# A change to a kernel

A Trainium2 kernel in raw Bass. Each change is traced through the code before it is run; then its result is given, and at the end why.

## The inputs

From the reference program:

~~~python
kernel_name = 'mk_flamingo_gated_d2_seqx_r4_423b48'
~~~

The reference program's inputs, by name, type and shape:

~~~text
x: float32 [8, 256, 512]
ctx_2048: float32 [8, 256, 512]
mask_BxS2_bk0: bool [8, 256]
g_xattn: float32 [2]
g_ffn: float32 [2]
L0_xattn_ssm_kernel: float32 [32, 512]
L0_xattn_D: float32 [32]
L0_ffn_w1: float32 [1408, 512]
L0_ffn_w2: float32 [1408, 512]
L0_ffn_w3: float32 [512, 1408]
L1_ffn_w1: float32 [2048, 512]
L1_ffn_w2: float32 [2048, 512]
L1_ffn_w3: float32 [512, 2048]
~~~

## The kernel

This version passes the check below. Parts that the changes do not touch are left out, as marked.

~~~python
from contextlib import ExitStack
import concourse.bass as bass
from concourse import mybir
ALU = mybir.AluOpType
ACT = mybir.ActivationFunctionType
F32 = mybir.dt.float32
# ... lines 7 to 12 stand in the diff
QMAX = 127.0
TINY = 1e-5
LN_EPS = 1e-5
NEG = -1e30
USCALE = 256.0
GSIZE = 64
def at(v, off, dims):
    return bass.AP(v.tensor, v.offset + off, [v.ap[0]] + dims)
def flamingo_two_layers(nc, xc, cx, ctxt_in, ctx_in, mask, g_xattn, g_ffn, taps_in, dskip, a_w, b_w, out):
    NT = xc.shape[0]
    L = xc.shape[2]
    B, C = ctx_in.shape[0], ctx_in.shape[1]
    H = taps_in.shape[0]
    E = C // H
    LB = L // P
    HALVES = C // P
    FA = a_w.shape[2] // LB
    FB = b_w.shape[2] // LB
    JA, JB = FA // P, FB // P
    G = 2
    NP = 36
    EX = 12
    SLOTS = 40
    NKV = LB * G * B * NP
    NCX = LB * G * B * EX
    TAP = taps_in.shape[1]
    AW = LB * FA
    AC = AW // 4
    BCH = 1024
    NBC = 3 * LB * FB // BCH
    PERW = NBC // 3
    NCB = FB // 512
    NGX, NGH = L // GSIZE, FB // GSIZE
    SC = 1.0 / float(L) ** 0.5
    CA = [(0, 512), (512, 512), (1024, 384)]
    UPA = [(2, 3), (0, 1), (4, 5)]
    CONV_ORDER = (2, 3, 0, 1)
    assert L == 512 and C == 256 and E == 8 and B == 8 and NT == H // G == B * HALVES and FA == 1408 and FB == 2048
    with ExitStack() as ctx:
# ... lines 52 to 55 left out
        x_sb = sb("x_sb", [P, NT, L])
        ident = sb("ident", [P, P])
# ... lines 58 to 75 left out
        d_first = sb("d_first", [P, 2 * G])
# ... lines 77 to 81 left out
        R_C = 8448
        R_F = R_C + 8192
        R_B = R_F + 10240
        R_M = R_B + 12288
        SPACE = R_M + 4608
        arena = sb("phase_space", [P, SPACE])
        def view(off, shape, dt=F32):
            n = 1
            for s in shape:
                n *= s
            words = n if dt == F32 else n // 2
            v = arena[:, off:off + words]
            if dt != F32:
                v = v.bitcast(dt)
            if len(shape) == 1:
                return v
            names = "abcd"[:len(shape)]
            return v.rearrange(f"p ({' '.join(names)}) -> p {' '.join(names)}", **dict(zip(names, shape)))
        a_wT = [view(R_A, [LB, FA], BF16), view(R_A + AW // 2, [LB, FA], BF16), view(R_A + AW, [JA, L], BF16)]
        a_flat = [view(R_A + w * AW // 2, [AW], BF16) for w in range(3)]
        kp_sb = view(R_A, [TAP])[0:H, :]
        kv = [view(R_C + k * NKV, [LB, G, B * NP]) for k in range(2)]
        cx_sb = [view(R_C + 2 * NKV + k * NCX, [NCX]) for k in range(2)]
        ctxT = view(R_C, [B, LB, C])
        prod = [[view(R_F + (2 * k + hh) * 32 * SLOTS, [32 * SLOTS]) for hh in range(G)] for k in range(2)]
        toep = [view(R_C + 2 * NKV + 2 * NCX + k * G * L, [G, L]) for k in range(2)]
# ... lines 108 to 113 stand in the diff
        fa_ti = [view(R_F + 2816 + k * FA // 2, [FA], BF16) for k in range(2)]
        fa_hT = [view(R_F + 4224 + k * FA // 2, [JA, P], BF16) for k in range(2)]
        fa_s = [view(R_F + 5632 + k * 512, [512]) for k in range(2)]
        fa_xh = [view(R_F + 6656 + k * L, [L]) for k in range(2)]
        fa_q = [view(R_F + 7680 + k * L, [L]) for k in range(2)]
        fa_qi = [view(R_F + 8704 + k * L // 2, [L], BF16) for k in range(2)]
        fa_qT = [view(R_F + 9216 + k * L // 2, [LB, P], BF16) for k in range(4)]
        b_wT = [view(R_B, [LB, FB], FP16), view(R_B + LB * FB // 2, [LB, FB], FP16),
                view(R_B + LB * FB, [JB, L], FP16)]
        b_flat = view(R_B, [3 * LB * FB], FP16)
        b_in = [view(R_B + AW + k * BCH, [BCH]) for k in range(6)] + [view(R_M + k * BCH, [BCH]) for k in range(4)]
        at_neg = view(R_M + 2048, [B, C])
        mask_u8 = view(R_M + 4096, [B * C // 2], BF16).bitcast(U8)
        at_xT = [view(R_A + k * L, [LB, P]) for k in range(2)]
        at_v = [view(R_A + 1024 + k * C, [C]) for k in range(4)]
        at_p = [view(R_A + 2048 + k * C, [C]) for k in range(4)]
        at_pT = [view(R_A + 3072 + k * C, [HALVES, P]) for k in range(2)]
        at_mem = [view(off, [HALVES, L]) for off in (R_A + 3584, R_A + 4608, R_B + AW + 4 * BCH, R_F + 1024, R_F + 2048, R_F + 4096,
                                                     R_A + 6656, R_F + 3072)]
        at_xh = fa_xh
        fb_h = [view(R_F + k * FB, [FB]) for k in range(2)]
        fb_s = [view(R_F + 4096 + k * 512, [512]) for k in range(2)]
        fb_xh = [view(R_F + 5120 + k * L, [L]) for k in range(2)]
        fb_gx = [view(R_F + 6144 + k * 4 * NGX, [4, NGX]) for k in range(2)]
        fb_gh = [view(R_F + 6208 + k * 4 * NGH, [4, NGH]) for k in range(2)]
        fb_qT = [view(R_F + 7680 + k * L, [2, LB, P], FP16) for k in range(2)]
        fb_qp = [view(R_F + 8704 + k * L, [2, L], FP16) for k in range(2)]
        fb_q = [view(R_A + 5632 + k * L, [L]) for k in range(2)]
# ... lines 142 to 145 left out
        def bank(i):
            return psum[:, i, :]
        def bank4(i):
            return psum[:, i, :].rearrange("p (k c) -> p k c", k=4)
        kpad = nc.dram_tensor("kpad", [H, TAP], F32, kind="Internal").ap()
        x2d = nc.dram_tensor("x_between", [HALVES, B, P, L], F32, kind="Internal").ap()
# ... lines 152 to 166 left out
        s_xh = sem("conv_x_normed")
        s_xt = sem("conv_x_transposed")
        s_qc = sem("conv_x_copied")
        s_kv = sem("pairs_ready")
        s_y = sem("conv_summed")
        s_prod = sem("products_ready")
        s_fold = sem("products_folded")
# ... lines 174 to 183 left out
        s_wr = sem("a_weight_rounded")
        s_ws = sem("a_weight_ternary")
# ... lines 186 to 250 left out
            nc.vector.bn_aggr(ln_ag[:, stage, n, :], ln_bn[:, stage, n % 2, :]).then_inc(s_ln[stage], 1)
        RS_STEPS = (2, 3, 3, 3)
        def ln_root(pool, stage, n):
            steps = RS_STEPS[stage]
            pool.wait_ge(s_ln[stage], 2 * n + 2)
            nc.gpsimd.tensor_scalar(ln_ve[:, stage, n:n + 1], ln_ag[:, stage, n, 1:2], LN_EPS, 1.0, ALU.add, ALU.mult
                                    ).then_inc(s_rs[stage], 1)
            if stage > 0:
                nc.gpsimd.tensor_scalar(ln_nm[:, stage, n:n + 1], ln_ag[:, stage, n, 0:1], -1.0, 1.0, ALU.mult, ALU.mult
                                        ).then_inc(s_rs[stage], 1)
            pool.wait_ge(s_rs[stage], steps * (n + 1) - 1)
            nc.gpsimd.tensor_tensor(ln_rs[:, stage, n:n + 1], ln_ve[:, stage, n:n + 1], neg_half[:, :], ALU.pow
                                    ).then_inc(s_rs[stage], 1)
        def ln_norm(pool, stage, n, dst, s_done):
            pool.wait_ge(s_rs[stage], RS_STEPS[stage] * (n + 1))
            nc.gpsimd.tensor_scalar(dst, x_sb[:, n, :], ln_nm[:, stage, n:n + 1], ln_rs[:, stage, n:n + 1],
                                    ALU.add, ALU.mult).then_inc(s_done, 1)
        def spread(row, groups):
# ... lines 269 to 281 stand in the diff
        SIGN_STEP = {3: 12, 5: 13, 6: 14, 7: 15, 8: 16, 13: 17, 15: 18}
        C_EARLY = {13: (0,), 14: (1, 2), 15: (3,)}
        C_STEP = {0: (4,), 1: (5,), 2: (6,), 3: (7,), 5: (8,), 6: (9, 10), 7: (11, 12), 8: (13, 14), 9: (15,)}
        VALID_STEP = {7: 0, 9: 1}
        NEG_STEP = {4: 0, 6: 1, 8: 2, 10: 3}
        def before(j):
            return sum(home % 8 == B_HOME[j] % 8 for home in B_HOME[:j])
        def chunk_of(v, j, size):
            return v[:, j * size:(j + 1) * size]
        with nc.Block() as block:
            @block.sync
            def _(sp):
                def load_context(n):
                    if n >= 2:
                        sp.wait_ge(s_kv, n)
                        if n == 2:
                            sp.wait_ge(s_first, 3)
                        sp.wait_ge(s_sq, n)
                    sp.dma_start(cx_sb[n % 2], cx[n]).then_inc(s_cx[n % 2], 16)
                def load_x(n):
                    sp.dma_start(x_sb[:, n, :], xc[n]).then_inc(s_xl[n], 16)
                def load_toeplitz(n):
                    if n >= 2:
                        sp.wait_ge(s_y, 2 * n - 2)
                    if n == 2:
                        sp.wait_ge(s_kpad, 16)
                    rows = (kpad if n >= 2 else taps_in)[n * G:n * G + G, :]
                    sp.dma_start(toep[n % 2], bass.AP(rows.tensor, rows.offset, [[1, P], [TAP, G], [1, L]])
                                 ).then_inc(s_tp[n % 2], 16)
                def load_first_toeplitz(hh, s_done):
# ... lines 312 to 321 stand in the diff
                    if t >= 4:
                        sp.wait_ge(f_up, 3 * (t - 4) + 3)
                    sp.dma_start_transpose(fa_qT[t % 4], fa_qi[t % 2]).then_inc(f_xT[t % 4], 16)
                def turn_hidden(t):
                    sp.wait_ge(f_ti, t + 1)
                    if t >= 2:
                        sp.wait_ge(f_dn, t - 1)
                    sp.dma_start_transpose(fa_hT[t % 2], fa_ti[t % 2]).then_inc(f_hT[t % 2], 16)
                def store_between(t):
                    sp.wait_ge(f_r, t + 1)
                    dst = x2d[t // B]
                    sp.dma_start(bass.AP(dst.tensor, dst.offset + (t % B) * 2 * E * L, [[P * L, B], [L, 2 * E], [1, L]]),
                                 x_sb[:, t, :]).then_inc(f_st[t // B], 16)
                def reload(i):
                    if i % B == 0:
                        sp.wait_ge(f_st[i // B], 16 * B)
                    sp.dma_start(x_sb[:, i, :], x2d[i // B, i % B]).then_inc(s_xl[i], 16)
                def load_b(j):
                    home = B_HOME[j]
                    if j == 0:
# ... lines 342 to 348 stand in the diff
                    if home >= 8:
                        sp.wait_ge(c_m, NT)
                    elif home in B_HOME[:j]:
                        sp.wait_ge(s_ba, max(q for q in range(j) if B_HOME[q] == home) + 1)
                    sp.dma_start(b_in[home], b_w[j // PERW][:, (j % PERW) * BCH:(j % PERW + 1) * BCH]
                                 ).then_inc(s_b[home % 8], 16)
                def load_rows(b):
                    if b == 0:
                        sp.wait_ge(s_y, 2 * NT)
                    sp.dma_start(ctxT[:, b, :, :].rearrange("p l c -> p (l c)"), ctxt_in[b]).then_inc(c_ctx[b], 16)
                def load_memory(b):
                    if b == 0:
                        sp.wait_ge(f_up, 3 * NT)
                    if b == 2:
                        sp.wait_ge(s_ba, 12)
                    if b == 3:
                        sp.wait_ge(f_r, NT)
                    sp.dma_start(at_mem[b], ctx_in[b].rearrange("(u p) l -> p u l", p=P)).then_inc(c_mem[b], 16)
                sp.dma_start(cx_sb[0][:, 0:NCX // 2], cx[0][:, 0:NCX // 2]).then_inc(s_cfirst, 16)
                load_first_toeplitz(0, s_tfirst)
                sp.dma_start(cx_sb[0][:, NCX // 2:NCX], cx[0][:, NCX // 2:NCX]).then_inc(s_cx[0], 16)
                load_x(0)
                load_first_toeplitz(1, s_tp[0])
                load_x(1)
                load_context(1)
                load_toeplitz(1)
                load_x(2)
                load_x(3)
                for n in range(NT):
                    if n + 4 < NT:
# ... lines 379 to 396 stand in the diff
                        turn_x(n + 2 - NT)
                for t in range(NT + 1):
                    if t >= 1:
                        turn_hidden(t - 1)
                    if t < NT - 2:
                        turn_x(t + 2)
                    if t >= 3:
                        store_between(t - 3)
                    if t in ROWS_FFN:
                        load_rows(ROWS_FFN[t])
                    if t in B_FFN:
                        load_b(B_FFN[t])
                    for i in RELOAD_FFN.get(t, ()):
                        reload(i)
                load_memory(0)
                reload(6)
                load_memory(1)
# ... lines 414 to 470 left out
                for part_l in range(2):
                    cols = slice(part_l * L // 2, (part_l + 1) * L // 2)
# ... lines 473 to 476 left out
            def _(pool):
                def pairs(n):
# ... lines 479 to 485 left out
                    rows = LB * G * B
                    kv_k = kv[k].rearrange("p l g c -> p (l g c)")
                    if n == 0:
                        for half in range(2):
# ... lines 490 to 492 left out
                            nc.gpsimd.tensor_tensor(at(kv_k, E + off * NP, [[NP, rows // 2], [E, 3], [1, E]]),
                                                    at(cx_sb[k], off * EX, [[EX, rows // 2], [0, 3], [1, E]]),
                                                    at(cx_sb[k], off * EX + 1, [[EX, rows // 2], [1, 3], [1, E]]), ALU.mult
                                                    ).then_inc(s_kv, 1)
                        return
                    nc.gpsimd.tensor_tensor(at(kv_k, E, [[NP, rows], [E, 3], [1, E]]),
                                            at(cx_sb[k], 0, [[EX, rows], [0, 3], [1, E]]),
                                            at(cx_sb[k], 1, [[EX, rows], [1, 3], [1, E]]), ALU.mult)
                    nc.gpsimd.tensor_tensor(at(kv_k, 32, [[NP, rows], [1, 4]]), at(cx_sb[k], 0, [[EX, rows], [1, 4]]),
                                            at(cx_sb[k], 4, [[EX, rows], [1, 4]]), ALU.mult).then_inc(s_kv, 1)
# ... lines 503 to 506 left out
                def finish_heads(n, hh):
# ... lines 508 to 511 left out
                    dst = at(res[n % 3].rearrange("p l c -> p (l c)"), hh * E, [[2 * E, LB * B], [1, E]])
                    nc.gpsimd.tensor_tensor(dst, at(pr, 0, [[SLOTS, LB * B], [1, E]]), at(pr, E, [[SLOTS, LB * B], [1, E]]),
                                            ALU.add).then_inc(s_fold3, 1)
                    pool.wait_ge(s_fold3, 2 * n + hh + 1)
                    nc.gpsimd.tensor_tensor(dst, dst, at(pr, 32, [[SLOTS, LB * B], [1, E]]), ALU.add).then_inc(s_res, 1)
# ... lines 517 to 546 left out
                nc.gpsimd.memset(ident[:, :], 0.0).then_inc(s_const, 1)
# ... lines 548 to 551 left out
                nc.gpsimd.affine_select(out=ident[:, :], in_=ident[:, :], compare_op=ALU.not_equal, fill=1.0,
# ... lines 553 to 596 left out
                        c_norm(t - (NT - 2))
                for i in range(NT):
                    if i + 2 < NT:
                        c_norm(i + 2)
                    if 6 <= i < 8:
                        b_norm(i - 6)
                    if 10 <= i < 12:
                        b_norm(i - 8)
                for n in range(NT - 1):
                    if n + 4 < NT:
                        b_norm(n + 4)
                    pool.wait_ge(g_r, n + 1)
                    pool.dma_start(out_t[(n % B) * HALVES + n // B], x_sb[:, n, :]).then_inc(g_st[n % 2], 16)
                for k in range(2):
                    pool.wait_ge(g_st[k], 16 * (NT // 2 - k))
                pool.wait_ge(f_st[1], 16 * (B + 2))
            @block.tensor
# ... lines 614 to 624 stand in the diff
                    pe.wait_ge(s_prod, freed)
                    for lb in range(LB):
                        last = nc.tensor.transpose(bank4(to)[:, lb, :], res[n % 3][:, lb, :], ident[:, :])
                    last.then_inc(s_rt, 1)
                def conv_part(n, hh, lo, li):
                    return nc.tensor.matmul(at(bank(4 * hh + lo), 0, [[64, B], [1, NP]]),
                                            toep[n % 2][:, hh, (lo - li) * P:(lo - li + 1) * P],
                                            kv[n % 2][:, li, hh, :], start=(li == 0), stop=(li == lo))
                def conv_block(n, hh, lo):
                    for li in range(lo + 1):
                        last = conv_part(n, hh, lo, li)
                    return last
                def warm_up():
                    pe.wait_ge(s_const, 2)
                    for _ in range(17):
                        nc.tensor.matmul(bank(7)[:, 0:P], ones[:, :], ones[:, :], start=True, stop=True)
                def first_conv():
# ... lines 642 to 645 left out
                    for lo, li in ((3, 0), (3, 1), (2, 0), (2, 1), (1, 0)):
                        conv_part(0, 0, lo, li)
                    pe.wait_ge(s_first, 2)
                    conv_part(0, 0, 0, 0)
                    conv_part(0, 0, 1, 1)
                    pe.wait_ge(s_sq, 2)
                    pe.wait_ge(s_first, 3)
                    pe.wait_ge(s_kv, 2)
                    conv_part(0, 0, 2, 2)
                    conv_part(0, 0, 3, 2)
                    last = conv_part(0, 0, 3, 3)
                    last.then_inc(s_y, 1)
                    turn_q(0)
                    pe.wait_ge(s_first, 4)
                    conv_block(0, 1, 3)
                    turn_q(1)
                    conv_block(0, 1, 2)
                    pe.wait_ge(s_qc, 1)
                    conv_block(0, 1, 0)
# ... lines 665 to 672 stand in the diff
                        pe.wait_ge(s_first, 6)
                    else:
# ... lines 675 to 682 stand in the diff
                    if n >= 2:
                        turn_result(n - 2, 5, 2 * n)
                    if n in TOT_STEP:
                        w = TOT_STEP[n]
                        pe.wait_ge(s_red, w + 1)
                        nc.tensor.matmul(bank(4)[:, w:w + 1], ones[:, :], tot[:, w:w + 1], start=True, stop=True
                                         ).then_inc(s_tot, 1)
                    for lo in CONV_ORDER:
                        if n in TOT_STEP and lo == 0:
                            pe.wait_ge(s_mean, 2 * TOT_STEP[n] + 1)
                        if n >= 2 and lo == 1:
                            pe.wait_ge(s_re, n - 1)
                        last = conv_block(n, 1, lo)
                    last.then_inc(s_y, 1)
                def a_chunk(t, c):
                    c0, w = CA[c]
                    if t >= 1:
                        pe.wait_ge(f_h, 3 * (t - 1) + c + 1)
                    elif c == 2:
                        pe.wait_ge(s_prod, 2 * NT)
                    else:
                        pe.wait_ge(s_prod, 2 * NT - 1)
                    for part in range(2):
                        for kk in range(LB):
                            last = nc.tensor.matmul(bank(UPA[c][part])[:, 0:w], fa_qT[t % 4][:, kk, :],
                                                    a_wT[part][:, kk, c0:c0 + w],
                                                    start=(kk == 0), stop=(kk == LB - 1))
                    last.then_inc(f_up, 1)
                def a_down_product(t):
# ... lines 712 to 716 left out
                    for c in range(JA):
                        last = nc.tensor.matmul(bank(6 + t % 2), fa_hT[t % 2][:, c, :], a_wT[2][:, c, :],
                                                start=(c == 0), stop=(c == JA - 1))
                    last.then_inc(f_dn, 1)
                def c_turn_x(i):
# ... lines 722 to 726 left out
                    for lb in range(LB):
                        last = nc.tensor.transpose(bank4(i % 2)[:, lb, :], at_xh[i % 2][:, lb * P:lb * P + P], ident[:, :])
                    last.then_inc(c_xt, 1)
                def scores(i):
# ... lines 731 to 736 left out
                    for c in range(LB):
                        last = nc.tensor.matmul(bank(2 + i % 2)[:, 0:C], at_xT[i % 2][:, c, :], ctxT[:, i % B, c, :],
                                                start=(c == 0), stop=(c == LB - 1))
                    last.then_inc(c_sc, 1)
                def turn_p(i):
# ... lines 742 to 746 left out
                    for c in range(HALVES):
                        last = nc.tensor.transpose(bank4(4)[:, c, :], at_p[i % 4][:, c * P:c * P + P], ident[:, :])
                    last.then_inc(c_pt, 1)
                def readout(i):
# ... lines 751 to 754 left out
                    elif i == 1:
                        pe.wait_ge(f_r, NT - 1)
                    for c in range(HALVES):
                        last = nc.tensor.matmul(bank(5 + i % 2), at_pT[i % 2][:, c, :], at_mem[i % B][:, c, :],
                                                start=(c == 0), stop=(c == HALVES - 1))
                    last.then_inc(c_ro, 1)
                def b_chunk(n, c):
# ... lines 762 to 764 left out
                    elif m == 0:
                        pe.wait_ge(c_xe, NT)
                    elif m == 1:
# ... lines 768 to 771 left out
                    for w in range(2):
                        for kk in range(2 * LB):
                            last = nc.tensor.matmul(bank(2 * (m % 3) + w), fb_qT[n % 2][:, kk % 2, kk // 2, :],
                                                    b_wT[w][:, kk // 2, c * 512:(c + 1) * 512],
                                                    start=(kk == 0), stop=(kk == 2 * LB - 1))
                    last.then_inc(g_up, 1)
                def b_last_down():
# ... lines 779 to 781 left out
                    for part_l in range(2):
                        cols = slice(part_l * L // 2, (part_l + 1) * L // 2)
                        for half in range(2):
                            if part_l == 0:
                                pe.wait_ge(h_T[k][half], 32 * (NT // 2))
                            for c in range(half * JB // 2, (half + 1) * JB // 2):
                                for part in range(2):
                                    last = nc.tensor.matmul(bank(6 + k if part_l == 0 else 0)[:, 0:L // 2], fb_hT[k][:, part, c, :], b_wT[2][:, c, cols],
                                                            start=(c == 0 and part == 0), stop=(c == JB - 1 and part == 1))
                        last.then_inc(g_dn, 1)
                def b_down(n):
                    k = n % 2
                    if n >= 2:
                        pe.wait_ge(g_r, n - 1)
                    elif n == 0:
                        pe.wait_ge(c_r, NT)
                    else:
                        pe.wait_ge(t_fac, 2)
                    for half in range(2):
                        pe.wait_ge(h_T[k][half], 32 * (n // 2 + 1))
                        for c in range(half * JB // 2, (half + 1) * JB // 2):
                            for part in range(2):
                                last = nc.tensor.matmul(bank(6 + k), fb_hT[k][:, part, c, :], b_wT[2][:, c, :],
                                                        start=(c == 0 and part == 0), stop=(c == JB - 1 and part == 1))
                    last.then_inc(g_dn, 1)
                warm_up()
                pe.wait_ge(s_const, 6)
                first_conv()
                for n in range(1, NT):
                    conv(n)
# ... lines 812 to 821 stand in the diff
                        turn_result(NT - 2 + t, 6 + t, 2 * NT)
                c_turn_x(0)
                c_turn_x(1)
                for i in range(NT):
                    scores(i)
                    if i == 0:
                        a_down_product(NT - 2)
                    if i >= 1:
                        turn_p(i - 1)
                    if 1 <= i < NT - 1:
                        c_turn_x(i + 1)
                    if i == 1:
                        a_down_product(NT - 1)
                    if i >= 2:
                        readout(i - 2)
                    if i == NT - 2:
                        pe.wait_ge(t_red, 1)
                        pe.wait_ge(f_r, NT)
                        nc.tensor.matmul(bank(7)[:, 0:2], ones[:, :], tot[:, 4:6], start=True, stop=True).then_inc(t_tot, 1)
# ... lines 841 to 846 left out
                readout(NT - 1)
                for n in range(NT):
                    if n >= 1:
                        pe.wait_ge(g_xT[n % 2], 16 * (n // 2 + 1))
                    for c in range(2 if n == 0 else 0, NCB):
                        b_chunk(n, c)
                    if n == 2:
                        pe.wait_ge(s_bs, NBC)
                    if 2 <= n < NT - 2:
                        b_down(n - 2)
                    if n == 2:
                        pe.wait_ge(t_red, 2)
                        pe.wait_ge(t_fac, 1)
                        nc.tensor.matmul(bank(7)[:, 2:3], ones[:, :], tot[:, 6:7], start=True, stop=True).then_inc(t_tot, 1)
                for n in range(NT - 4, NT - 1):
                    b_down(n)
                b_last_down()
            @block.scalar
# ... lines 865 to 878 stand in the diff
                    kv_0 = kv[0].rearrange("p l g c -> p (l g c)")
                    nc.scalar.activation(at(kv_0, half * rows * NP, [[NP, rows], [1, E]]),
                                         at(cx_sb[0], half * rows * EX, [[EX, rows], [1, E]]), ACT.Square).then_inc(s_sq, 1)
                def square(n):
                    act.wait_ge(s_cx[n % 2], 16 * (n // 2 + 1))
                    if n >= 2:
                        act.wait_ge(s_y, 2 * n - 2)
                    kv_k = kv[n % 2].rearrange("p l g c -> p (l g c)")
                    nc.scalar.activation(at(kv_k, 0, [[NP, LB * G * B], [1, E]]),
# ... lines 888 to 894 stand in the diff
                def copy_result(n, bk):
                    act.wait_ge(s_rt, n + 1)
                    if n >= 2:
                        act.wait_ge(s_r0, n - 1)
                    nc.scalar.activation(rt[n % 2], bank(bk), ACT.Copy, scale=gates[:, 0:1]).then_inc(s_re, 1)
                def sum_weight(w, j):
                    act.wait_ge(s_w[w][j // 2], 32)
                    nc.scalar.activation(chunk_of(a_flat[w], j, AC), chunk_of(w_in[w % 2], j, AC), ACT.Abs,
                                         accum_out=a_abs[:, w, j:j + 1]).then_inc(s_wa, 1)
                def ternary(w, j):
                    if j == 0:
                        act.wait_ge(s_mean, 2 * w + 2)
                    src = chunk_of(w_in[w % 2], j, AC)
                    nc.scalar.activation(src, src, ACT.Identity, bias=magic[:, 0:1], scale=a_inv[:, w:w + 1]
                                         ).then_inc(s_wr, 1)
                    act.wait_ge(s_wr, 4 * w + j + 1)
                    nc.scalar.activation(chunk_of(a_flat[w], j, AC), src, ACT.Sign, bias=magic[:, 1:2]).then_inc(s_ws, 1)
                def a_round_x(t):
# ... lines 913 to 917 left out
                    nc.scalar.activation(sm[:, t % 4, 3:5], a_mean[:, 0:2], ACT.Copy, scale=sm[:, t % 4, 1:2]
                                         ).then_inc(f_us, 1)
                def a_silu(t, c):
# ... lines 921 to 927 left out
                    nc.scalar.activation(fa_s[m % 2][:, 0:w], bank(UPA[c][0])[:, 0:w], ACT.Silu,
                                         scale=sm[:, t % 4, 3:4]).then_inc(f_si, 1)
                def a_round_h(t):
# ... lines 931 to 935 left out
                    nc.scalar.activation(sm[:, t % 4, 8:9], a_down[:, :], ACT.Copy, scale=sm[:, t % 4, 6:7]
# ... lines 937 to 944 left out
                def c_copy_x(i):
# ... lines 946 to 950 left out
                    nc.scalar.activation(at_xT[i % 2], bank4(i % 2), ACT.Copy).then_inc(c_xe, 1)
# ... lines 952 to 958 left out
                def copy_p(i):
# ... lines 960 to 962 left out
                    nc.scalar.activation(at_pT[i % 2], bank4(4)[:, 0:HALVES, :], ACT.Copy).then_inc(c_pe, 1)
# ... lines 964 to 966 left out
                def fb_high_x(n):
                    act.wait_ge(g_u, n + 1)
                    if n >= 2:
                        act.wait_ge(g_xT[n % 2], 16 * (n // 2))
                    nc.scalar.activation(fb_qp[n % 2][:, 0, :], fb_q[n % 2], ACT.Copy).then_inc(g_hi, 1)
                act.dma_start(d_first[:, :], dskip[0:2 * G].rearrange("(a n) -> a n", a=1).to_broadcast([P, 2 * G])
                              ).then_inc(s_tfirst, 16)
                square_first(0)
                square_first(1)
                act.dma_start(kp_sb, taps_in).then_inc(s_kin, 16)
                act.dma_start(d_sb[:, :], dskip.rearrange("(h a) -> h a", a=1)).then_inc(s_kin, 16)
                act.dma_start(gates[:, 0:2], g_xattn.rearrange("(a n) -> a n", a=1).to_broadcast([P, 2])
                              ).then_inc(s_gate, 16)
                act.dma_start(gates[:, 2:4], g_ffn.rearrange("(a n) -> a n", a=1).to_broadcast([P, 2])
                              ).then_inc(s_gate, 16)
                norm_q(0)
                copy_q(0)
                norm_q(1)
# ... lines 985 to 995 stand in the diff
                        act.wait_ge(s_tanh, 1)
                        act.wait_ge(s_const, 6)
                    if n >= 2:
                        copy_result(n - 2, 5)
                    for w in range(3):
                        for j in range(4):
                            if ABS_STEP[w, j] == n:
                                sum_weight(w, j)
                            if TERN_STEP[w, j] == n:
                                ternary(w, j)
                    if NT - 3 <= n < NT - 1:
                        a_round_x(n + 3 - NT)
                for t in range(NT):
                    a_silu(t, 0)
                    if t >= 1:
                        a_round_h(t - 1)
                    a_silu(t, 1)
# ... lines 1013 to 1038 left out
                def fb_silu(n, c):
# ... lines 1040 to 1045 left out
                    nc.scalar.activation(fb_s[m % 2], bank(2 * (m % 3)), ACT.Silu, scale=fb_sm[:, n % 4, 2:3]
# ... lines 1047 to 1051 left out
                def high_h(n, g):
# ... lines 1053 to 1055 left out
                    nc.scalar.activation(fb_tp[n % 2][:, 0, g * 512:(g + 1) * 512], fb_t[n % 2][:, g * 512:(g + 1) * 512],
                                         ACT.Copy).then_inc(h_hi, 1)
# ... lines 1058 to 1084 left out
            def _(dve):
                def products(n, hh):
                    dve.wait_ge(s_y, 2 * n + hh + 1)
                    dve.wait_ge(s_qc, n + 1)
# ... lines 1089 to 1091 left out
                    q = q_ext[n % 3][:, hh, :]
                    pr = prod[n % 2][hh]
                    rows = LB * B
                    nc.vector.tensor_tensor(at(pr, 0, [[SLOTS, rows], [E, 4], [1, E]]), at(y, 0, [[64, rows], [1, 32]]),
                                            at(q, 0, [[EX, rows], [1, 4], [1, E]]), ALU.mult)
                    nc.vector.tensor_tensor(at(y, NP, [[64, rows], [E, 3], [1, E]]), at(y, E, [[64, rows], [E, 3], [1, E]]),
                                            at(q, 0, [[EX, rows], [0, 3], [1, E]]), ALU.mult)
                    nc.vector.tensor_tensor(at(pr, 32, [[SLOTS, rows], [4, 2], [1, 4]]),
                                            at(y, 32, [[64, rows], [0, 2], [1, 4]]),
                                            at(q, 4, [[EX, rows], [4, 2], [1, 4]]), ALU.mult).then_inc(s_fold, 1)
                    dve.wait_ge(s_fold, 2 * n + hh + 1)
                    side = at(pr, 1, [[SLOTS, rows], [9, 3], [1, E]])
                    nc.vector.tensor_tensor(side, side, at(y, NP, [[64, rows], [E, 3], [1, E]]), ALU.add).then_inc(s_prod, 1)
                def fold_heads(n, hh):
                    dve.wait_ge(s_prod, 2 * n + hh + 1)
                    pr = prod[n % 2][hh]
                    rows = LB * B
                    nc.vector.tensor_tensor(at(pr, 0, [[SLOTS, rows], [1, 16]]), at(pr, 0, [[SLOTS, rows], [1, 16]]),
                                            at(pr, 16, [[SLOTS, rows], [1, 16]]), ALU.add).then_inc(s_fold2, 1)
                def a_weight_mean(w):
                    dve.wait_ge(s_tot, w + 1)
                    nc.vector.tensor_scalar(a_mean[:, w:w + 1], bank(4)[:, w:w + 1], 1.0 / (FA * L), TINY,
# ... lines 1114 to 1127 left out
                def a_product(t, c):
# ... lines 1129 to 1137 left out
                    nc.vector.scalar_tensor_tensor(fa_h[t % 2][:, c0:c0 + w], bank(UPA[c][1])[:, 0:w], sm[:, t % 4, 4:5],
# ... lines 1139 to 1149 left out
                def a_residual(t):
                    dve.wait_ge(f_dn, t + 1)
                    dve.wait_ge(f_ds, t + 1)
                    nc.vector.scalar_tensor_tensor(x_sb[:, t, :], bank(6 + t % 2), sm[:, t % 4, 8:9], x_sb[:, t, :],
# ... lines 1154 to 1163 left out
                def masked(i):
# ... lines 1165 to 1169 left out
                    nc.vector.tensor_tensor_reduce(at_v[i % 4], bank(2 + i % 2)[:, 0:C], at_neg[:, i % B, :], -SC, -NEG,
# ... lines 1171 to 1177 left out
                def c_residual(i):
                    dve.wait_ge(c_ws, 2 * i + 2)
                    dve.wait_ge(c_ro, i + 1)
                    nc.vector.scalar_tensor_tensor(x_sb[:, i, :], bank(5 + i % 2), asm[:, i % 4, 3:4], x_sb[:, i, :],
# ... lines 1182 to 1185 left out
                def group_scales(src, gx, sm_k, s_steps, base):
                    nc.vector.tensor_reduce(gx[:, 0, :], grouped(src), AX.X, ALU.max, apply_absolute_value=True
# ... lines 1188 to 1223 left out
                def fb_product(n, c):
                    m = NCB * n + c
                    dve.wait_ge(g_si, m + 1)
                    nc.vector.scalar_tensor_tensor(fb_h[n % 2][:, c * 512:(c + 1) * 512], bank(2 * (m % 3) + 1),
# ... lines 1228 to 1252 left out
                def b_residual(n):
# ... lines 1254 to 1257 left out
                    nc.vector.scalar_tensor_tensor(x_sb[:, n, :], bank(6 + n % 2), fb_sm[:, n % 4, 6:7], x_sb[:, n, :],
                                                   ALU.mult, ALU.add).then_inc(g_r, 1)
                def b_last_residual():
# ... lines 1261 to 1264 left out
                    for part_l in range(2):
                        cols = slice(part_l * L // 2, (part_l + 1) * L // 2)
                        dve.wait_ge(g_dn, NT + part_l)
                        nc.vector.scalar_tensor_tensor(x_sb[:, n, cols], bank(6 + n % 2 if part_l == 0 else 0)[:, 0:L // 2], fb_sm[:, n % 4, 6:7],
                                                       x_sb[:, n, cols], ALU.mult, ALU.add).then_inc(g_r, 1)
                def fold_first_d(n, hh):
                    diag = toep[n][:, hh, 0:P]
                    nc.vector.scalar_tensor_tensor(diag, at(ident[:, :], P - 1, [[-1, P]]),
                                                   d_first[:, n * G + hh:n * G + hh + 1], diag, ALU.mult, ALU.add
                                                   ).then_inc(s_first, 1)
                def first_pairs(half):
                    dve.wait_ge(s_cx[0] if half else s_cfirst, 16)
                    rows = LB * G * B // 2
                    kv_0 = kv[0].rearrange("p l g c -> p (l g c)")
                    nc.vector.tensor_tensor(at(kv_0, half * rows * NP + 32, [[NP, rows], [1, 4]]),
                                            at(cx_sb[0], half * rows * EX, [[EX, rows], [1, 4]]),
                                            at(cx_sb[0], half * rows * EX + 4, [[EX, rows], [1, 4]]), ALU.mult
# ... lines 1282 to 1300 left out
                for n in range(NT):
                    products(n, 0)
                    if n in TOT_STEP:
                        a_weight_mean(TOT_STEP[n])
                    fold_heads(n, 0)
                    if n in TOT_STEP:
                        w = TOT_STEP[n]
# ... lines 1308 to 1317 left out
                    if n == max(TOT_STEP) + 1:
                        dve.wait_ge(s_tanh, 1)
                        nc.vector.tensor_tensor(a_down[:, :], a_mean[:, 2:3], gates[:, 2:3], ALU.mult).then_inc(s_tanh, 1)
                    if n + 1 in TOT_STEP:
                        w = TOT_STEP[n + 1]
# ... lines 1323 to 1349 left out
                for i in range(NT):
# ... lines 1351 to 1376 left out
                    if i == NT - 1:
                        dve.wait_ge(t_tot, 1)
                        nc.vector.tensor_scalar(b_fac[:, 0:2], bank(7)[:, 0:2], 1.0 / (FB * L), 1.0 / (QMAX * USCALE),
# ... lines 1380 to 1391 left out
                for n in range(NT - 1):
                    if n not in (1, 2):
                        fb_product(n, 0)
                    if n == 3:
                        dve.wait_ge(t_tot, 2)
                        nc.vector.tensor_scalar(b_fac[:, 2:3], bank(7)[:, 2:3], 1.0 / (FB * L), 1.0 / (QMAX * USCALE),
# ... lines 1398 to 1404 left out
                    elif n >= 3:
# ... lines 1406 to 1455 left out
def kernel(**inputs):
# ... lines 1457 to 1460 left out
    B, C, L = x.shape
    laid = {"x_tiles": x.reshape(B, C // 16, 16, L).transpose(1, 0, 2, 3).reshape(C // 16, P, L)}
    heads = c.reshape(B, C // 16, 2, 8, L // P, P)[..., ::-1][:, :, :, [0, 1, 2, 3, 4, 5, 6, 7, 0, 1, 2, 3]]
    laid["context_heads"] = heads.transpose(1, 5, 4, 2, 0, 3).reshape(C // 16, P, -1)
    laid["context_turned"] = c.reshape(B, C, L // P, P).transpose(0, 3, 2, 1).reshape(B, P, -1)
# ... lines 1466 to 1471 left out
    for layer in ("L0", "L1"):
        w1, w2, w3 = (np.asarray(inputs[f"{layer}_ffn_w{i}"]) for i in (1, 2, 3))
        rows = [w.reshape(-1, L // P, P).transpose(2, 1, 0).reshape(P, -1) for w in (w1, w2)]
        rows.append(w3.T.reshape(-1, P, L).transpose(1, 0, 2).reshape(P, -1))
# ... lines 1476 to 1486 left out
~~~

## The check

Each version is built for the chip and then run in the instruction-level simulator with its race detector on. The run must end, and the outputs must be finite and agree with the reference within bounds. A version can fail by a data race, a semaphore race, a deadlock, NaN or inf, wrong values, a read of memory that it has not written, or a refusal by the build. The simulator fills memory that was never written with NaN and refuses most reads of bytes that still belong to an earlier tile.

## Change 1, to the kernel above

~~~diff
--- before.py
+++ after.py
@@ -7,6 +7,7 @@
 BF16 = mybir.dt.bfloat16
 FP16 = mybir.dt.float16
 U8 = mybir.dt.uint8
+U16 = mybir.dt.uint16
 AX = mybir.AxisListType
 P = 128
 MAGIC = 1.5 * 2.0 ** 23
@@ -108,6 +109,8 @@
         w_in = [view(R_B + k * AW, [AW]) for k in range(2)]
         xh_c = [view(R_B + 2 * AW + k * L, [L]) for k in range(2)]
         q_ext = [view(off, [G, 384]) for off in (R_M, R_M + 768, R_F + 5120)]
+        q_planes = view(R_F + 5888, [2 * L], BF16).bitcast(U16)
+        qT_planes = view(R_M + 4096, [2 * LB, P], BF16).bitcast(U16)
         res = [view(R_M + 1536 + k * L, [LB, P]) for k in range(3)]
         rt = [view(R_M + 3072 + k * L, [L]) for k in range(2)]
         fa_h = [view(R_F + k * FA, [FA]) for k in range(2)]
@@ -269,13 +272,13 @@
             return row.unsqueeze(2).to_broadcast([P, groups, GSIZE])
         def grouped(v):
             return v.rearrange("p (g c) -> p g c", c=GSIZE)
-        ABS_STEP = {(w, j): s for w, s in ((0, 2), (1, 4), (2, 9)) for j, s in ((0, s), (1, s), (2, s + 1), (3, s + 1))}
-        ABS_STEP[1, 2] = 4
-        TOT_STEP = {4: 0, 6: 1, 11: 2}
-        TERN_STEP = {(w, j): s for w, s in ((0, 5), (1, 7), (2, 12)) for j, s in ((0, s), (1, s), (2, s + 1), (3, s + 1))}
+        ABS_STEP = {(w, j): step for w, steps in enumerate(((1, 1, 2, 2), (3, 3, 4, 5), (7, 8, 9, 10)))
+                    for j, step in enumerate(steps)}
+        TOT_STEP = {3: 0, 6: 1, 11: 2}
+        TERN_STEP = {(w, j): (4, 8, 12)[w] + j for w in range(3) for j in range(4)}
         B_HOME = (0, 1, 2, 3, 4, 5, 6, 7, 1, 2, 3, 4, 5, 6, 7, 3, 5, 6, 7, 5, 6, 7, 8, 9)
-        B_EARLY = {10: 0, 11: 1, 12: 2, 13: 3, 14: 4}
-        B_FFN = {1: 5, 3: 6, 5: 7, 7: 8, 8: 9, 9: 10, 10: 11, 11: 12, 12: 13, 13: 14}
+        B_EARLY = {12: 0, 13: 1, 14: 2, 15: 3}
+        B_FFN = {0: 4, 1: 5, 3: 6, 5: 7, 7: 8, 8: 9, 9: 10, 10: 11, 11: 12, 12: 13, 13: 14}
         ROWS_FFN = {0: 0, 2: 1, 4: 2, 6: 3, 14: 4}
         RELOAD_FFN = {11: (0,), 12: (1,), 13: (2,), 14: (3,), 15: (4, 5)}
         NBA = 12
@@ -312,10 +315,15 @@
                     row = taps_in[hh:hh + 1, :]
                     sp.dma_start(toep[0][:, hh, :], bass.AP(row.tensor, row.offset, [[1, P], [1, L]])
                                  ).then_inc(s_done, 16)
+                def turn_q_planes(n):
+                    sp.wait_ge(s_xt, 2 + 16 * (n - 2))
+                    sp.wait_ge(s_xh, 2 * n)
+                    sp.wait_ge(s_qc, n)
+                    sp.dma_start_transpose(qT_planes, q_planes).then_inc(s_xt, 16)
                 def load_weight(w, j):
                     if w == 2:
-                        sp.wait_ge(s_wr, 4)
-                        sp.wait_ge(s_ws, 4)
+                        sp.wait_ge(s_wr, j + 1)
+                        sp.wait_ge(s_ws, j + 1)
                     sp.dma_start(chunk_of(w_in[w % 2], j, AC), a_w[w][:, j * AC:(j + 1) * AC]).then_inc(s_w[w][j // 2], 16)
                 def turn_x(t):
                     sp.wait_ge(f_qi, t + 1)
@@ -342,7 +350,7 @@
                         sp.wait_ge(s_wr, 8)
                         sp.wait_ge(s_ws, 8)
                     if j == 5:
-                        sp.wait_ge(s_xt, NT)
+                        sp.wait_ge(s_xh, 2 * NT - 2)
                     if j == 6:
                         sp.wait_ge(s_rt, NT)
                         sp.wait_ge(s_prod, 2 * NT)
@@ -379,18 +387,22 @@
                         load_x(n + 4)
                     if n + 2 < NT:
                         load_context(n + 2)
-                    for w, first in ((0, 0), (1, 2), (2, 7)):
+                    for w, first in ((0, 0), (1, 2)):
                         if n in (first, first + 1):
                             load_weight(w, 2 * (n - first))
                             load_weight(w, 2 * (n - first) + 1)
+                    if 5 <= n < 9:
+                        load_weight(2, n - 5)
                     if n == 0:
                         sp.wait_ge(s_dadd, 1)
                         sp.dma_start(kpad[:, :], kp_sb).then_inc(s_kpad, 16)
                     if n + 2 < NT:
+                        turn_q_planes(n + 2)
                         load_toeplitz(n + 2)
                     if n in B_EARLY:
                         load_b(B_EARLY[n])
                     if n == 15:
+                        sp.wait_ge(s_qc, NT)
                         sp.dma_start(mask_u8, mask.rearrange("b c -> (b c)").rearrange("(a n) -> a n", a=1)
                                      .to_broadcast([P, B * C])).then_inc(s_gate, 16)
                     if n >= NT - 2:
@@ -614,11 +626,8 @@
             def _(pe):
                 def turn_q(n):
                     pe.wait_ge(s_xh, n + 1)
-                    if n >= 2:
-                        pe.wait_ge(s_qc, n)
-                        pe.wait_ge(s_prod, 2 * n - 3)
                     for lb in range(LB):
-                        last = nc.tensor.transpose(bank4(4 + n if n < 2 else 0)[:, lb, :], xh_c[n % 2][:, lb * P:lb * P + P], ident[:, :])
+                        last = nc.tensor.transpose(bank4(4 + n)[:, lb, :], xh_c[n % 2][:, lb * P:lb * P + P], ident[:, :])
                     last.then_inc(s_xt, 1)
                 def turn_result(n, to, freed):
                     pe.wait_ge(s_res, 2 * n + 2)
@@ -665,8 +674,6 @@
                     pe.wait_ge(s_qc, 2)
                     conv_block(0, 1, 1).then_inc(s_y, 1)
                 def conv(n):
-                    if n + 1 < NT:
-                        turn_q(n + 1)
                     pe.wait_ge(s_kv, n + 2)
                     pe.wait_ge(s_sq, n + 2)
                     if n == 1:
@@ -675,8 +682,6 @@
                         pe.wait_ge(s_tp[n % 2], 16 * (n // 2 + 1))
                     pe.wait_ge(s_prod, 2 * n - 1)
                     for lo in CONV_ORDER:
-                        if lo == 0 and n + 1 < NT:
-                            pe.wait_ge(s_qc, n + 2)
                         last = conv_block(n, 0, lo)
                     last.then_inc(s_y, 1)
                     pe.wait_ge(s_prod, 2 * n)
@@ -812,10 +817,12 @@
                 for t in range(NT):
                     pe.wait_ge(f_xT[t % 4], 16 * (t // 4 + 1))
                     if t == 0:
-                        pe.wait_ge(s_ws, 12)
+                        pe.wait_ge(s_ws, 8)
                     a_chunk(t, 0)
                     a_chunk(t, 1)
                     a_chunk(t, 2)
+                    if t == 2:
+                        pe.wait_ge(s_ws, 12)
                     if t >= 2:
                         a_down_product(t - 2)
                     if t < 2:
@@ -865,14 +872,31 @@
             def _(act):
                 def copy_q(n):
                     act.wait_ge(s_xt, n + 1)
-                    if n >= 3:
-                        act.wait_ge(s_fold, 2 * n - 4)
-                    src = bank(4 + n if n < 2 else 0)
+                    src = bank(4 + n)
                     dst = q_ext[n % 3].rearrange("p g c -> p (g c)")
                     nc.scalar.activation(at(dst, 0, [[384, G], [EX, LB * B], [1, E]]),
                                          at(src, 0, [[E, G], [2 * E, LB * B], [1, E]]), ACT.Copy)
                     nc.scalar.activation(at(dst, E, [[384, G], [EX, LB * B], [1, 4]]),
                                          at(src, 0, [[E, G], [2 * E, LB * B], [1, 4]]), ACT.Copy).then_inc(s_qc, 1)
+                def split_q(n):
+                    act.wait_ge(s_xh, 2 * n - 1)
+                    if n >= 3:
+                        act.wait_ge(s_xt, 2 + 16 * (n - 2))
+                    src = xh_c[n % 2].bitcast(U16)
+                    for half in range(2):
+                        last = nc.scalar.activation(q_planes[:, half * L:(half + 1) * L], at(src, half, [[2, L]]), ACT.Copy)
+                    last.then_inc(s_xh, 1)
+                def join_q(n):
+                    act.wait_ge(s_xt, 2 + 16 * (n - 1))
+                    if n >= 3:
+                        act.wait_ge(s_fold, 2 * n - 4)
+                    src = qT_planes.rearrange("p k c -> p (k c)")
+                    dst = q_ext[n % 3].rearrange("p g c -> p (g c)").bitcast(U16)
+                    for half in range(2):
+                        for first, width in ((0, E), (E, 4)):
+                            last = nc.scalar.activation(at(dst, 2 * first + half, [[768, G], [2 * EX, LB * B], [2, width]]),
+                                                        at(src, half * L, [[E, G], [2 * E, LB * B], [1, width]]), ACT.Copy)
+                    last.then_inc(s_qc, 1)
                 def square_first(half):
                     act.wait_ge(s_cx[0] if half else s_cfirst, 16)
                     rows = LB * G * B // 2
@@ -888,7 +912,7 @@
                                          at(cx_sb[n % 2], 0, [[EX, LB * G * B], [1, E]]), ACT.Square).then_inc(s_sq, 1)
                 def norm_q(n):
                     act.wait_ge(s_off, n + 1)
-                    if n >= 2:
+                    if 2 <= n < 4:
                         act.wait_ge(s_xt, n - 1)
                     nc.scalar.activation(xh_c[n % 2], x_sb[:, n, :], ACT.Identity, bias=ln_off[:, n:n + 1],
                                          scale=ln_rs[:, 0, n:n + 1]).then_inc(s_xh, 1)
@@ -985,11 +1009,15 @@
                 for n in range(NT):
                     if n == 2:
                         act.wait_ge(s_kpad, 16)
+                    if n == 0:
+                        copy_q(1)
+                    elif n + 1 < NT:
+                        join_q(n + 1)
                     if n + 1 < NT:
-                        copy_q(n + 1)
                         square(n + 1)
                     if n + 2 < NT:
                         norm_q(n + 2)
+                        split_q(n + 2)
                     if n == 0:
                         act.wait_ge(s_gate, 32)
                         nc.scalar.activation(gates[:, :], gates[:, :], ACT.Tanh).then_inc(s_tanh, 1)
~~~

### Trace

Step 1. The hunks, in order.
- `U16` is added.
- `q_planes` (R_F+5888) and `qT_planes` (R_M+4096) are new views of the arena.
- `ABS_STEP`, `TOT_STEP`, `TERN_STEP`, `B_EARLY` and `B_FFN` are rescheduled.
- `turn_q_planes` is a new DMA transpose on SP that adds 16 to `s_xt`. `load_weight` for w=2 now waits per chunk.
- `load_b(5)` waits on `s_xh` instead of `s_xt`.
- The SP loop spreads the w=2 loads over n=5..8, calls `turn_q_planes(n+2)`, and waits `s_qc` before the mask load.
- PE's `turn_q` remains for n<2 only, so its waits on `s_qc` and `s_prod` go, and `conv` loses its `s_qc` wait.
- PE's `s_ws` wait is split into 8 and 12.
- ACT gains `split_q` and `join_q`, and `norm_q` waits on `s_xt` only for n=2,3.
- The ACT loop calls the new functions.

Step 2. Space. `q_planes` holds 1024 two-byte elements, 512 words, so R_F+5888..6400. `q_ext[2]` ends at 5120+768=5888 and `prod` ends at 5120, so these do not meet. `fa_s` (5632..6656) does overlap it, but ACT writes `fa_s` after its loop, and `join_q(15)` has by then waited for the last transpose. `qT_planes` covers R_M+4096..4608, exactly to `SPACE`, and `rt` ends at 4096. `mask_u8` shares those bytes; the new `sp.wait_ge(s_qc, NT)` closes that.

Step 3. Data path. `at(src, half, [[2, L]])` takes the low halves, then the high halves. A ScalarE copy works in fp32, and 16-bit integers are exact there. The transpose turns eight 128-wide blocks: k=0..3 low, k=4..7 high. `join_q` writes at `2 * first + half` with steps 768, 2*EX and 2, each double those of `copy_q`, and reads at `half * L`. Values 0..3 of each group are repeated at slots 8..11 as before. The operands have a partition dim and three free dims. The transpose is two-byte, issued from SP, into SBUF, with 128 partitions and 32-byte-aligned offsets. The skill's DMA page names bf16 and fp16 as its two-byte types; whether a uint16 label is refused, the printed lines do not show.

Step 4. `s_xt` counts. PE brings it to 2. `turn_q_planes(2)` waits for 2 before adding 16, so `copy_q`'s waits for 1 and 2 cannot be met by the DMA. Transpose n waits for 2+16(n-2), so no two are in flight together. `join_q(2)` waits 18, `join_q(9)` waits 130, `join_q(15)` waits 226, each being its own transpose complete.

Step 5. `s_xh` counts. `norm_q(0)` and `norm_q(1)` give 2; then each n adds two, so after `norm_q(n)` it is 2n-1 and after `split_q(n)` it is 2n. The waits 2n-1 and 2n fit, and the last is 30 = `2 * NT - 2`. `norm_q(4)` overwrites `xh_c[0]`, read by `split_q(2)`; `split_q(3)` has already waited for 5, which includes that completion. `norm_q(2)` and `norm_q(3)` still wait for PE's turns.

Step 6. Could the buffers be overwritten early? `split_q(n)` waits for transpose n-1 before rewriting `q_planes`. Transpose n waits `s_qc >= n`, so `join_q(n-1)` has read `qT_planes`. `join_q(n)` waits `s_fold >= 2n-4`, which is `products(n-3, 1)`, the last reader of `q_ext[n % 3]`. None of these is open.

Step 7. PE banks. `turn_q` used bank 0 for n≥2; of PE's work in the conv loop, only conv uses it now. `conv(n)` waits `s_prod >= 2n-1` for banks 0..3 and `2 * n` for the others. The removed waits guarded only the removed transposes.

Step 8. Deadlock over the schedule. ACT trip n runs `join_q(n+1)`, which needs the SP transpose from trip n-1. SP trip n-1 waits for `split_q(n+1)` and `s_qc >= n+1`, both from ACT trip n-1. At SP n=8, `load_weight(2, 3)` needs `ternary(0, 3)` at ACT step 7; `sum_weight(2, 2)` at step 9 needs it, and SP n=8 asks nothing of ACT step 9. `load_b(0)` at SP n=12 needs `s_ws` 8, given at ACT step 11. No cycle appears.

Step 9. Counts of the weight work. `s_wa` rises in order: w=0 at steps 1,1,2,2, w=1 at 3,3,4,5, w=2 at 7..10, each before its `TOT_STEP` of 3, 6, 11. Ternary runs 4..7, 8..11, 12..15, so `s_wr` at `4 * w + j + 1` matches. PE's first up products need w=0,1, hence `s_ws` 8; `a_down_product(0)` runs at t=2 after the wait for 12.

Step 10. Moving `ABS_STEP[0, 0]` from 2 to 1 moves a write: `sum_weight(0, 0)` writes `chunk_of(a_flat[0], 0, AC)`. AW=5632 and AC=1408 bf16 elements, so it covers words R_A..R_A+704 on all partitions. Does anything else live there? `kp_sb = view(R_A, [TAP])[0:H, :]` starts at R_A on 32 partitions. SP reads it in trip 0: `sp.dma_start(kpad[:, :], kp_sb).then_inc(s_kpad, 16)`. The guard on ACT is `if n == 2: act.wait_ge(s_kpad, 16)`, which the change leaves at trip 2. Formerly the first write of `a_flat[0]` was in trip 2, right behind it. Now it is in trip 1, ahead of it.

Step 11. Does another wait on ACT up to trip 1 imply that the store finished? `sum_weight(0, 0)` waits `s_w[0][0] >= 32`; those loads are issued in SP trip 0 before the kpad store. `square(2)` waits `s_cx[0]` and `s_y >= 2`; that context load also precedes the store, and conv 0 uses taps straight from `taps_in`. `norm_q(3)` waits `s_off`, fed by the x statistics. SP itself waits `s_kpad` only in `load_toeplitz(2)`, after `turn_q_planes(2)` was issued, and what that load releases is conv 2.

Step 12. The nearest candidate is `join_q(2)`, which waits `s_xt >= 18`: the transpose issued behind the kpad store on the same SP queue. The skill's DMA page says completion is not FIFO per issuing engine and nothing orders DMAs across the 16 engines. It does grant that, within one queue of one engine, a later descriptor's completion means the earlier one has finished reading. That would help only if the transpose used every engine of the store, which no printed line states; the page names the completion semaphore as the ordering to use. So the store's read of `kp_sb` and ACT's write at trip 1 lack an ordering wait.

Step 13. Weighing. The new q path holds together in counts, layout and buffers. The fault is the reschedule: the `a_flat[0]` write now precedes the `s_kpad` wait that protected `kp_sb`. A detector working from semaphores should report ACT against the DMA read at R_A, whatever the actual timing. Residual doubt lies in the detector granting same-queue order through `s_xt`. The forecast is a data race.

Verdict before the run: it fails with a data race (chance of passing: 24 in 100).

### Result

The version passed the check. It also gave the right result on a Trainium2 chip.

## Why change 1 passed

A near version produced NaN or inf:

~~~text
NonfiniteError: phase_space has 263 nan elements, 0.200653076171875%
~~~

From that version to this one:

~~~diff
--- before.py
+++ after.py
@@ -111,5 +111,5 @@
         q_ext = [view(off, [G, 384]) for off in (R_M, R_M + 768, R_F + 5120)]
         q_planes = view(R_F + 5888, [2 * L], BF16).bitcast(U16)
-        qT_planes = view(R_M + 4096, [2 * LB, P], BF16)
+        qT_planes = view(R_M + 4096, [2 * LB, P], BF16).bitcast(U16)
         res = [view(R_M + 1536 + k * L, [LB, P]) for k in range(3)]
         rt = [view(R_M + 3072 + k * L, [L]) for k in range(2)]
@@ -320,5 +320,5 @@
                     sp.wait_ge(s_xh, 2 * n)
                     sp.wait_ge(s_qc, n)
-                    sp.dma_start_transpose(qT_planes, q_planes.bitcast(BF16)).then_inc(s_xt, 16)
+                    sp.dma_start_transpose(qT_planes, q_planes).then_inc(s_xt, 16)
                 def load_weight(w, j):
                     if w == 2:
@@ -891,5 +891,5 @@
                     if n >= 3:
                         act.wait_ge(s_fold, 2 * n - 4)
-                    src = qT_planes.rearrange("p k c -> p (k c)").bitcast(U16)
+                    src = qT_planes.rearrange("p k c -> p (k c)")
                     dst = q_ext[n % 3].rearrange("p g c -> p (g c)").bitcast(U16)
                     for half in range(2):
~~~

The easiest place to break is the type under which the split words cross the DMA. `split_q` puts the low halves of fp32 values in one plane and the high halves in the other. Read as bf16, a low half is arbitrary bits, and about 1 pattern in 256 is all-ones in the exponent field; almost all of those are NaN.

The near version transposed with `q_planes.bitcast(BF16)` into a BF16 `qT_planes`. Its message fits exactly: 263 elements at 0.200653076171875% is 263 of 131072, which is 128 partitions times 1024 elements, one whole plane buffer. The 65536 low halves predict about 256 such patterns. So the data were probably sound and the checker judged their label; the message does not name the instruction, and a chip run of the near version is not shown.

Here `.bitcast(U16)` on both views, with `sp.dma_start_transpose(qT_planes, q_planes)`, makes the words integers. The message and the three changed lines together bear out the rule for this DMA transpose: a float-typed source is scanned for NaN. ScalarE's fp32 arithmetic holds 16-bit integers exactly, and `join_q` writes the halves back with steps 768, `2 * EX` and 2.

The counts on `s_xt`, `s_xh` and `s_qc` order each transpose against its neighbours.

The trace in hindsight. Steps 12 and 13 went wrong. Steps 10 and 11 hold: the early write of `a_flat[0]` ahead of `act.wait_ge(s_kpad, 16)` is real, and the passing version has it. Step 12 dismissed `act.wait_ge(s_xt, 2 + 16 * (n - 1))`, which for `join_q(2)` waits for 18: the transpose queued on SP behind the `kp_sb` store. The hazard is a write after a read. The DMA page says that within one queue of one engine a later descriptor's completion guarantees the earlier one has finished reading.

The store has `H` = 32 rows, hence 16 engines by that page's rule; the transpose's engine count is not printed. Step 12 turned that gap into a forecast of a race. Likely this queue order satisfied the detector, but the pass does not name the pair or settle the chip's order in general.

Step 3 left open only whether the U16 label would be refused. It never asked what a bf16 label would do to raw low halves, which `at(src, half, [[2, L]])` showed.

To carry over. When fp32 words are split into 16-bit halves for a DMA transpose, check that every operand carrying them has an integer type. For a write after a DMA read, check whether a later DMA on the same queue has been waited for and covers the same engines.
